# A change to a kernel

A Trainium2 kernel in raw Bass. Each change is traced through the code before it is run; then its result is given, and at the end why.

## The inputs

From the reference program:

~~~python
kernel_name = 'mk_audio_tower_d2_tok_audfeat512_r4_9948c1'
~~~

The reference program's inputs, by name, type and shape:

~~~text
x: float32 [4, 750, 23]
L0_tok_W: float32 [128, 115]
L0_tok_b: float32 [128]
L0_tok_gamma: float32 [128]
L0_tok_beta: float32 [128]
L0_attn_Wq: float32 [128, 128]
L0_attn_bq: float32 [128]
L0_attn_Wk: float32 [128, 128]
L0_attn_bk: float32 [128]
L0_attn_Wv: float32 [128, 128]
L0_attn_bv: float32 [128]
L0_attn_Wo: float32 [128, 128]
L0_attn_bo: float32 [128]
L0_ffn_Wq: float32 [1024, 128]
L0_ffn_bq: float32 [1024]
L0_ffn_keys: float32 [8, 2, 128, 64]
L0_ffn_w_down_embed: float32 [16384, 128]
L0_ffn_w_up_embed: float32 [16384, 128]
L1_attn_conv_w: float32 [128, 1, 3]
L1_attn_conv_b: float32 [128]
L1_attn_w_qkv: float32 [128, 384]
L1_attn_b_qkv: float32 [384]
L1_attn_w_o: float32 [128, 128]
L1_attn_b_o: float32 [128]
L1_ffn_Wg: float32 [128, 8]
L1_ffn_W1: float32 [8, 128, 512]
L1_ffn_b1: float32 [8, 512]
L1_ffn_W2: float32 [8, 512, 128]
L1_ffn_b2: float32 [8, 128]
~~~

## The kernel

This version passes the check below. Parts that the changes do not touch are left out, as marked.

~~~python
from contextlib import ExitStack
import concourse.bass as bass
from concourse import mybir
F32 = mybir.dt.float32
U32 = mybir.dt.uint32
ALU = mybir.AluOpType
ACT = mybir.ActivationFunctionType
AX = mybir.AxisListType
B, T_IN, D_IN = 4, 750, 23
CONTEXT = 5
T_REAL = T_IN - CONTEXT + 1
C = 128
ROWS = 125
TPB = 6
NT = B * TPB
T_PAD = ROWS * TPB
TOK = B * T_PAD
HALF = T_REAL // 2
H, DH = 8, 16
EPS = 1e-5
KEYS0 = 498
PAIRS0 = (KEYS0 - 2) // 2
KEYS0_PAD = 500
VW = DH + 1
PK_HEADS, PK_TOP = 8, 8
PK_ROWS = PK_HEADS * PK_TOP
RING = 16
NEG = -1.0e30
SCALE0 = DH ** -0.5
SCALE1 = C ** -0.5
EXPERTS, FF = 8, 512
FCH = EXPERTS * FF // C
GROUP = 500
TILES = H * TPB
PIECES = TILES // TPB
N_LOADS = 10
GELU_A, GELU_B = 0.7978845608028654, 0.044715
def audio_tower(nc, t):
    with ExitStack() as ctx:
        def sb(name, shape, dt=F32):
            return ctx.enter_context(nc.sbuf_tensor(name, shape, dt))
        def sem(name):
            return ctx.enter_context(nc.semaphore(name))
        h_tok = sb("h_tok", [ROWS, NT, C])
        xn_tok = sb("xn_tok", [ROWS, NT, C])
        xT = sb("xT", [C, TOK + ROWS])
        o_tok = sb("o_tok", [ROWS, B, TPB, C])
        v_b = sb("v_b", [ROWS, H, TPB, VW])
        QTb = sb("QTb", [C, T_PAD])
        KTb = sb("KTb", [C, T_PAD])
        att = sb("att", [C, 8 * T_PAD])
        arena = sb("arena", [C, 16384])
        q_slot = [sb(f"q_slot{s}", [DH, T_PAD]) for s in range(2)]
        k_slot = [sb(f"k_slot{s}", [DH, T_PAD]) for s in range(2)]
        ident = sb("ident", [C, C])
        iota8 = sb("iota8", [C, PK_TOP])
        ones_row = sb("ones_row", [1, ROWS])
        tokw = sb("tokw", [CONTEXT * D_IN, C])
        cols = sb("cols", [C, 64])
        a0w = sb("a0w", [C, 6, C])
# ... lines 61 to 70 left out
        m16 = sb("m16", [ROWS, 2, 16])
        negmax = sb("negmax", [ROWS, 3])
        recip = sb("recip", [ROWS, TPB])
        qhT = sb("qhT", [C, 4, ROWS])
# ... lines 75 to 82 left out
        r_ij = sb("r_ij", [ROWS, 2, 64])
        idx = [sb(f"idx{p}", [C, PK_ROWS], U32) for p in range(2)]
        w_next = sb("w_next", [ROWS, H, 8])
        w_cur = sb("w_cur", [ROWS, PK_ROWS])
        pk8 = sb("pk8", [ROWS, H])
        q_cur = sb("q_cur", [ROWS, C])
        xdot = sb("xdot", [ROWS, PK_ROWS])
        gl = sb("gl", [ROWS, 3, 2 * RING])
        vals = sb("vals", [ROWS, PK_ROWS])
        usum = sb("usum", [ROWS, C])
        lg = sb("lg", [ROWS, NT, EXPERTS])
        lg_m = sb("lg_m", [ROWS, NT])
        top_p = sb("top_p", [ROWS, NT, EXPERTS])
        p_i = sb("p_i", [ROWS, 2, NT])
        COL = dict(tok_b=0, gamma=1, beta=2, bq=3, bqs=4, bk=5, bks=6, conv=7, conv_b=10,
                   l1q=11, l1k=12, pkbq=13, b1=21, b2=53)
        def col(name, i=0):
            return cols[:, COL[name] + i:COL[name] + i + 1]
        psum = ctx.enter_context(nc.psum_tensor("psum", [C, 8 * 512], F32))
        bank = [psum[:, 512 * i:512 * i + 512] for i in range(8)]
        BANK_PT, BANK_O, BANK_X, BANK_Y, BANK_SUM = 2, 4, 5, 6, 7
        def A(at, n, p=C):
            return arena[0:p, at:at + n]
        q_dram = nc.dram_tensor("q_dram", [H, DH, T_PAD], F32, kind="Internal").ap()
        k_dram = nc.dram_tensor("k_dram", [H, DH, T_PAD], F32, kind="Internal").ap()
        loaded_tok = sem("loaded_tok")
        loaded_all = sem("loaded_all")
        loaded_ffn = sem("loaded_ffn")
        arrived = sem("arrived")
        go_pe = sem("go_pe")
        go_act = sem("go_act")
# ... lines 114 to 118 left out
        dve_to_act = sem("dve_to_act")
        dve_self = sem("dve_self")
        q_used = sem("q_used")
        k_used = sem("k_used")
        qk_here = sem("qk_here")
        qk_stored = sem("qk_stored")
        slot_loaded = [sem(f"slot_loaded{s}") for s in range(2)]
        slot_free = [sem(f"slot_free{s}") for s in range(2)]
        s_ready = sem("s_ready")
        s_free = sem("s_free")
        s_masked = sem("s_masked")
        s_max = sem("s_max")
        s_rest = sem("s_rest")
        e_ready = sem("e_ready")
        p_ready = sem("p_ready")
        t_ready = sem("t_ready")
        pt_ready = sem("pt_ready")
        o_ready = sem("o_ready")
        o_free = sem("o_free")
        qh_ready = sem("qh_ready")
# ... lines 139 to 146 left out
        gathered = [sem(f"gathered{c}") for c in range(4)]
        ring_free = [sem(f"ring_free{c}") for c in range(4)]
        vals_ready = sem("vals_ready")
        up_ready = sem("up_ready")
        usum_ready = sem("usum_ready")
        usum_free = sem("usum_free")
        memory_done = sem("memory_done")
        z_ready = sem("z_ready")
# ... lines 155 to 157 left out
        stored = sem("stored")
        patches = A(0, B * T_REAL, CONTEXT * D_IN).rearrange("p (b n) -> p b n", b=B)
        yT = A(3000, TOK)
        cosT, sinT = A(6000, T_PAD), A(6750, T_PAD)
        mask0 = A(7500, TPB * KEYS0_PAD, ROWS).rearrange("p (i n) -> p i n", i=TPB)
        rot_q, rot_k = ([A(at, T_PAD), A(at + T_PAD, T_PAD)] for at in (10500, 12500))
        xc = A(12000, KEYS0_PAD)
        G = arena[:, :].rearrange("p (k r d) -> p k r d", k=4, r=RING)
        w1 = A(0, FCH * C).rearrange("p (m c) -> p m c", m=FCH)
        w2 = A(4096, FCH * C).rearrange("p (m c) -> p m c", m=FCH)
        wT = [A(8192, TOK), A(11192, TOK)]
        xs = A(14192, 2 * 2 * 4 * C, ROWS).rearrange("p (j i g c) -> p j i g c", j=2, i=2, g=4)
        def T(k, p=ROWS, n=T_PAD):
            return att[0:p, T_PAD * k:T_PAD * k + n]
        sm0 = [T(k) for k in range(3)]
        w_a, w_b = T(0), [T(1), T(2)]
        pr = [T(3 + k) for k in range(3)]
        pt = [T(6), T(7)]
        xn_b = att[0:ROWS, 0:TPB * C].rearrange("p (i c) -> p i c", i=TPB)
        xTb, conv_t, conv_x = T(2, C), T(3, C), T(4, C)
        oT = [T(0, C, GROUP), T(1, C, GROUP)]
        g_act = [[T(2 * m + i, C, GROUP) for i in range(2)] for m in range(2)]
        g_sum = [T(4 + m, C, GROUP) for m in range(2)]
        yT_ffn = T(6, C, GROUP)
        visible = [sum(1 for s in range(T_REAL) if s <= ROWS * i + ROWS - 1 and not (s >= 4 and s % 3 == 1))
                   for i in range(TPB)]
        chunks0 = [-(-v // ROWS) for v in visible]
        def n_chunks(layer, n):
            return chunks0[n % TPB] if layer == 0 else TPB
        def mix_steps(k):
            return [(i, k - PIECES * i - 4) for i in range(TPB) if 0 <= k - PIECES * i - 4 <= 8]
        STEPS = TILES + 5
        def rank_step(k):
            return divmod(k, PIECES) if k < TILES else (None, None)
        block = ctx.enter_context(nc.Block())
        @block.sync
        def _(sp):
            for k in range(CONTEXT):
                sp.dma_start(patches[D_IN * k:D_IN * (k + 1), :, :],
                             t["x"][:, :, k:k + T_REAL]).then_inc(loaded_tok, 16)
            sp.dma_start(tokw[:, :], t["tok_W"]).then_inc(loaded_tok, 16)
            sp.dma_start(cols[:, :], t["cols"]).then_inc(loaded_tok, 16)
            sp.dma_start(ident[:, :], t["ident"]).then_inc(loaded_tok, 16)
            loads = ((a0w[:, :, :], t["a0w"]), (rows1[:, :, :], t["rows1"]),
                     (cosT, t["cosT"]), (sinT, t["sinT"]), (mask0, t["mask0"]), (iota8[:, :], t["iota8"]),
                     (pkwq[:, :], t["pkwq"]), (pkkeys[:, :], t["pkkeys"]),
                     (a1w[:, :, :], t["a1w"]), (wg[:, :], t["Wg"]))
# ... lines 205 to 207 left out
            def heads():
# ... lines 209 to 214 left out
                for h in range(H):
# ... lines 216 to 218 left out
                    sp.dma_start(q_slot[s][:, :], q_dram[h]).then_inc(slot_loaded[s], 16)
                    sp.dma_start(k_slot[s][:, :], k_dram[h]).then_inc(slot_loaded[s], 16)
            with sp.Fori(0, 2 * B - 1):
                heads()
# ... lines 223 to 229 left out
            for b in range(B):
# ... lines 231 to 233 left out
                sp.dma_start(t["out"][b, full:T_REAL, :],
                             h_tok[0:T_REAL - full, TPB * b + TPB - 1, :]).then_inc(stored, 16)
            sp.wait_ge(stored, 16 * 2 * B)
        @block.tensor
        def _(pe):
            def meet():
                pe.drain().then_inc(arrived, 1)
                pe.wait_ge(go_pe, 1)
                pe.sem_inc(go_pe, -1)
            def norm_transpose():
                for j in range(NT // 4):
                    pe.wait_ge(dve_ready, 1)
                    pe.sem_inc(dve_ready, -1)
                    for k in range(4):
                        ins = pe.transpose(bank[j][:, ROWS * k:ROWS * (k + 1)], xn_tok[:, 4 * j + k, :],
                                           ident[0:ROWS, 0:ROWS])
                    ins.then_inc(mm_ready, 1)
            def scores(layer, n):
                h, i = divmod(n, TPB)
                s = h % 2
                if i == 0:
                    pe.wait_ge(slot_loaded[s], 32)
                    pe.sem_inc(slot_loaded[s], -32)
                lhsT = q_slot[s][:, ROWS * i:ROWS * (i + 1)]
                if layer == 0:
                    w = ROWS * chunks0[i]
                    pe.matmul(bank[n % 2][0:ROWS, 0:w], lhsT, k_slot[s][:, 0:w],
                              start=True, stop=True).then_inc(s_ready, 1)
                else:
                    pe.wait_ge(s_free, 1)
                    pe.sem_inc(s_free, -1)
                    pe.matmul(bank[0][0:ROWS, :], lhsT, k_slot[s][:, 0:512], start=True, stop=True)
                    pe.matmul(bank[1][0:ROWS, 0:T_REAL - 512], lhsT, k_slot[s][:, 512:T_REAL],
                              start=True, stop=True).then_inc(s_ready, 1)
            def transposes(layer, n):
                if n:
                    pe.wait_ge(pt_ready, 1)
                    pe.sem_inc(pt_ready, -1)
                pe.wait_ge(p_ready, 1)
                pe.sem_inc(p_ready, -1)
                for c in range(n_chunks(layer, n)):
                    if layer == 0:
                        dst = bank[BANK_PT + n % 2][0:ROWS, ROWS * c:ROWS * (c + 1)]
                    else:
                        dst = bank[BANK_PT + c // 3][0:ROWS, ROWS * (c % 3):ROWS * (c % 3 + 1)]
                    ins = pe.transpose(dst, pr[n % 3][:, ROWS * c:ROWS * (c + 1)], ident[0:ROWS, 0:ROWS])
                ins.then_inc(t_ready, 1)
            def values(layer, n):
                h, i = divmod(n, TPB)
                if n == TILES - 1:
                    pe.wait_ge(pt_ready, 1)
                    pe.sem_inc(pt_ready, -1)
                if i == 0:
                    pe.wait_ge(o_free, 1)
                    pe.sem_inc(o_free, -1)
                last = n_chunks(layer, n) - 1
                for c in range(last + 1):
                    ins = pe.matmul(bank[BANK_O][0:ROWS, VW * i:VW * (i + 1)],
                                    pt[n % 2][:, ROWS * c:ROWS * (c + 1)], v_b[:, h, c, :],
                                    start=(c == 0), stop=(c == last))
                if i == TPB - 1:
                    ins.then_inc(o_ready, 1)
            def pk_queries(g, n):
                pe.wait_ge(scores_free, 1)
                pe.sem_inc(scores_free, -1)
                for hh in range(4):
                    ins = pe.matmul(bank[BANK_X][:, ROWS * hh:ROWS * (hh + 1)],
                                    pkwq[:, C * (4 * g + hh):C * (4 * g + hh + 1)], xT[:, bass.ds(n * ROWS, ROWS)],
                                    start=True, stop=True)
                ins.then_inc(qh_ready, 1)
            def pk_scores(g):
                pe.wait_ge(qh_here, 1)
                pe.sem_inc(qh_here, -1)
                for c, bk in ((0, BANK_Y), (1, BANK_X)):
                    for hh in range(4):
                        h = 4 * g + hh
                        ins = pe.matmul(bank[bk][0:ROWS, C * hh:C * (hh + 1)], qhT[64 * c:64 * (c + 1), hh, :],
                                        pkkeys[64 * c:64 * (c + 1), C * h:C * (h + 1)], start=True, stop=True)
                ins.then_inc(scores_ready, 1)
            def pk_sum(c):
                if c == 0:
                    pe.wait_ge(usum_free, 1)
                    pe.sem_inc(usum_free, -1)
                pe.wait_ge(up_ready, 1)
                pe.sem_inc(up_ready, -1)
                for r in range(RING // 4):
                    ins = pe.matmul(bank[BANK_SUM][0:ROWS, :], ident[0:ROWS, 0:ROWS],
                                    G[0:ROWS, c, 4 * r:4 * r + 4, C:2 * C],
                                    start=(c == 0 and r == 0), stop=(c == 3 and r == RING // 4 - 1))
                ins.then_inc(ring_free[c] if c < 3 else usum_ready, 1)
            def pk_rank_piece(r, n):
                if r in (0, 2):
                    pk_queries(r // 2, n)
                if r in (1, 3):
                    pk_scores(r // 2)
            def steps(layer, b=None):
                if layer is not None:
                    scores(layer, 0)
                for k in range(STEPS):
                    if layer == 1 and k + 1 < TILES:
                        scores(1, k + 1)
                    if b is not None:
                        i, r = rank_step(k)
                        if i is not None:
                            pk_rank_piece(r, b * TPB + (i + 1))
                        for _, u in mix_steps(k):
                            if u in (3, 4, 7, 8):
                                pk_sum({3: 0, 4: 1, 7: 2, 8: 3}[u])
                    if layer is not None and 1 <= k <= TILES:
                        transposes(layer, k - 1)
                    if layer == 0 and k + 1 < TILES:
                        scores(0, k + 1)
                    if layer is not None and 2 <= k <= TILES + 1:
                        values(layer, k - 2)
            def attention_out(w_o, b_row):
                def out_mm(j):
                    pe.wait_ge(act_ready_pe, 1)
                    pe.sem_inc(act_ready_pe, -1)
                    if j >= 2:
                        pe.wait_ge(dve_ready, 1)
                        pe.sem_inc(dve_ready, -1)
                    for k in range(4):
                        dst = bank[2 + j % 2][0:ROWS, C * k:C * (k + 1)]
                        pe.matmul(dst, oT[j % 2][:, ROWS * k:ROWS * (k + 1)], w_o, start=True, stop=False)
                        ins = pe.matmul(dst, ones_row[:, :], b_row, start=False, stop=True)
                    ins.then_inc(mm_ready_v, 1)
                for j in range(NT // 4):
                    for k in range(4):
                        b, i = divmod(4 * j + k, TPB)
                        ins = pe.transpose(bank[j % 2][:, ROWS * k:ROWS * (k + 1)],
                                           o_tok[:, b, i, :], ident[0:ROWS, 0:ROWS])
                    ins.then_inc(mm_ready, 1)
                    if j:
                        out_mm(j - 1)
                out_mm(NT // 4 - 1)
                pe.wait_ge(dve_ready, 2)
                pe.sem_inc(dve_ready, -2)
                meet()
# ... lines 372 to 464 left out
                def hidden(m):
                    for i in range(2):
                        pe.matmul(bank[2 * (m % 2) + i][:, 0:GROUP], w1[:, m, :],
                                  wT[i][:, bass.ds(g * GROUP, GROUP)], start=True, stop=True).then_inc(z_ready, 1)
# ... lines 469 to 487 left out
        def _(act):
            def meet():
                act.drain().then_inc(arrived, 1)
                act.wait_ge(go_act, 1)
                act.sem_inc(go_act, -1)
            def norm_part(to_pe=False):
                act.wait_ge(dve_to_act, 1)
                act.sem_inc(dve_to_act, -1)
                act.activation(std[0:ROWS, :], std[0:ROWS, :], ACT.Sqrt).then_inc(act_ready, 1)
                for j in range(NT // 4):
                    act.wait_ge(mm_ready, 1)
                    act.sem_inc(mm_ready, -1)
                    ins = act.copy(xT[:, GROUP * j:GROUP * (j + 1)], bank[j][:, 0:GROUP])
                    if to_pe:
                        ins.then_inc(act_ready_pe, 1)
            def exp0(n):
                w = ROWS * chunks0[n % TPB]
                act.wait_ge(s_masked, 1)
                act.sem_inc(s_masked, -1)
                act.activation(pr[n % 3][:, 0:w], sm0[n % 3][:, 0:w], ACT.Exp,
                               bias=negmax[:, n % 3:n % 3 + 1], scale=-1.0).then_inc(p_ready, 1)
            def exp_all(n):
                act.wait_ge(s_max, 1)
                act.sem_inc(s_max, -1)
                act.activation(pr[n % 3][:, 0:T_REAL], psum[0:ROWS, 0:T_REAL], ACT.Exp,
                               bias=negmax[:, n % 3:n % 3 + 1], scale=SCALE1).then_inc(s_free, 1)
            def exp_rest(n):
                act.wait_ge(s_rest, 1)
                act.sem_inc(s_rest, -1)
                act.activation(w_b[n % 2][:, 0:T_REAL], w_b[n % 2][:, 0:T_REAL], ACT.Exp,
                               bias=negmax[:, n % 3:n % 3 + 1], scale=SCALE1).then_inc(e_ready, 1)
            def move(layer, n):
                act.wait_ge(t_ready, 1)
                act.sem_inc(t_ready, -1)
                if layer == 0:
                    w = ROWS * chunks0[n % TPB]
                    act.copy(pt[n % 2][:, 0:w], bank[BANK_PT + n % 2][0:ROWS, 0:w]).then_inc(pt_ready, 1)
                else:
                    both = psum[0:ROWS, 512 * BANK_PT:512 * (BANK_PT + 2)].rearrange("p (a n) -> p a n", a=2)
                    act.copy(pt[n % 2].rearrange("p (a n) -> p a n", a=2),
                             both[:, :, 0:375]).then_inc(pt_ready, 1)
            def pk_queries(g):
                act.wait_ge(qh_ready, 1)
                act.sem_inc(qh_ready, -1)
                for hh in range(4):
                    ins = act.activation(qhT[:, hh, :], bank[BANK_X][:, ROWS * hh:ROWS * (hh + 1)],
                                         ACT.Identity, bias=col("pkbq", 4 * g + hh))
                ins.then_inc(qh_here, 1)
            def pk_exp():
                act.wait_ge(exp_in, 1)
                act.sem_inc(exp_in, -1)
                act.activation(w_next[:, :, :], w_next[:, :, :], ACT.Exp).then_inc(exp_out, 1)
            def pk_tanh():
                act.wait_ge(tanh_in, 1)
                act.sem_inc(tanh_in, -1)
                act.activation(gl[:, 2, :], gl[:, 0, :], ACT.Tanh, scale=GELU_A).then_inc(tanh_out, 1)
            def pk_up(c):
                if c % 2 == 0:
                    act.wait_ge(vals_ready, 1)
                    act.sem_inc(vals_ready, -1)
                for r in range(RING):
                    up = G[0:ROWS, c, r, C:2 * C]
                    k = RING * c + r
                    ins = act.activation(up, up, ACT.Copy, scale=vals[:, k:k + 1])
                ins.then_inc(up_ready, 1)
            def pk_rank_piece(r):
                if r in (0, 2):
                    pk_queries(r // 2)
                if r == 5:
                    pk_exp()
            def steps(layer, memory=False):
                for k in range(STEPS):
                    if layer == 0:
                        if k < TILES:
                            exp0(k)
                        if 1 <= k <= TILES:
                            move(0, k - 1)
                    if layer == 1:
                        if 1 <= k <= TILES:
                            exp_rest(k - 1)
                        if 2 <= k <= TILES + 1:
                            move(1, k - 2)
                        if k < TILES:
                            exp_all(k)
                    if memory:
                        for _, u in mix_steps(k):
                            if u in (1, 5):
                                pk_tanh()
                        i, r = rank_step(k)
                        if i is not None:
                            pk_rank_piece(r)
                        for _, u in mix_steps(k):
                            if u in (2, 3, 6, 7):
                                pk_up({2: 0, 3: 1, 6: 2, 7: 3}[u])
            def attention_out():
                for j in range(NT // 4):
                    act.wait_ge(mm_ready, 1)
                    act.sem_inc(mm_ready, -1)
                    act.copy(oT[j % 2], bank[j % 2][:, 0:GROUP]).then_inc(act_ready_pe, 1)
                meet()
            act.wait_ge(loaded_tok, 16 * 8)
            for j in range(2 * B):
                b, f = divmod(j, 2)
                at = T_PAD * b + HALF * f
                act.wait_ge(mm_ready, 1)
                act.sem_inc(mm_ready, -1)
                act.activation(yT[:, at:at + HALF], bank[j][:, 0:HALF], ACT.Relu,
                               bias=col("tok_b")).then_inc(act_ready, 1)
            act.wait_ge(dve_to_act, 1)
            act.sem_inc(dve_to_act, -1)
# ... lines 598 to 612 left out
            def project1():
# ... lines 614 to 617 left out
                act.sem_inc(mm_ready, -1)
                act.copy(xTb[:, 0:GROUP], bank[0][:, 0:GROUP])
                act.copy(xTb[:, GROUP:T_PAD], bank[1][:, 0:T_PAD - GROUP]).then_inc(act_ready, 1)
                act.wait_ge(mm_ready, 1)
                act.sem_inc(mm_ready, -1)
                for w, (dst, bias) in enumerate(((QTb, col("l1q")), (KTb, col("l1k")))):
                    for f in range(2):
                        ins = act.activation(dst[:, 375 * f:375 * (f + 1)], bank[2 + 2 * w + f][:, 0:375],
                                             ACT.Identity, bias=bias)
                ins.then_inc(qk_here, 1)
                meet()
            act.sem_inc(s_free, 1)
            for r in range(6):
                pk_rank_piece(r)
            steps(None, True)
            meet()
            project1()
            with act.Fori(1, B):
                steps(1, True)
                meet()
                project1()
# ... lines 639 to 643 left out
            act.sem_inc(dve_to_act, -1)
            act.activation(lg[:, :, :], lg[:, :, :], ACT.Exp).then_inc(act_ready, 1)
            for j in range(NT // 4):
                for i in range(2):
# ... lines 648 to 652 left out
            with act.Fori(0, TOK // GROUP):
                for m in range(FCH):
                    for i in range(2):
                        act.wait_ge(z_ready, 1)
                        act.sem_inc(z_ready, -1)
                        act.activation(g_act[m % 2][i], bank[2 * (m % 2) + i][:, 0:GROUP], ACT.Gelu,
                                       bias=col("b1", m)).then_inc(g_ready, 1)
            meet()
        @block.vector
        def _(dve):
            def settle(ins):
                ins.then_inc(dve_self, 1)
                dve.wait_ge(dve_self, 1)
                dve.sem_inc(dve_self, -1)
            def meet():
                settle(dve.drain())
                dve.wait_ge(arrived, 2)
                dve.sem_inc(arrived, -2)
                dve.sem_inc(go_pe, 1)
                dve.sem_inc(go_act, 1)
            def norm_part():
# ... lines 674 to 678 left out
                settle(ins)
                dve.tensor_scalar(std[0:ROWS, :], mv[0:ROWS, :, 1], EPS, None, ALU.add).then_inc(dve_to_act, 1)
                dve.wait_ge(act_ready, 1)
                dve.sem_inc(act_ready, -1)
                settle(dve.reciprocal(rstd[0:ROWS, :], std[0:ROWS, :]))
                for n in range(NT):
                    ins = dve.tensor_scalar(xn_tok[:, n, :], h_tok[:, n, :], mv[0:ROWS, n, 0:1],
                                            rstd[0:ROWS, n:n + 1], ALU.subtract, ALU.mult)
                    if n % 4 == 3:
                        ins.then_inc(dve_ready, 1)
            def mask_and_max(n):
                i = n % TPB
                w = ROWS * chunks0[i]
                dve.wait_ge(s_ready, 1)
                dve.sem_inc(s_ready, -1)
                dve.tensor_tensor_reduce(sm0[n % 3][:, 0:w], bank[n % 2][0:ROWS, 0:w], mask0[:, i, 0:w],
                                         -SCALE0, -NEG, ALU.add, ALU.min,
                                         negmax[:, n % 3:n % 3 + 1]).then_inc(s_masked, 1)
            def top16(n):
                s_n = psum[0:ROWS, 0:T_REAL]
                top = m16[:, n % 2, :]
                dve.wait_ge(s_ready, 1)
                dve.sem_inc(s_ready, -1)
                settle(dve.max(top[:, 0:8], s_n))
                dve.match_replace(w_a[:, 0:T_REAL], top[:, 0:8], s_n, NEG).then_inc(dve_self, 1)
                dve.tensor_scalar(negmax[:, n % 3:n % 3 + 1], top[:, 0:1], -SCALE1, None,
                                  ALU.mult).then_inc(s_max, 1)
                dve.wait_ge(dve_self, 1)
                dve.sem_inc(dve_self, -1)
                settle(dve.max(top[:, 8:16], w_a[:, 0:T_REAL]))
                dve.match_replace(w_b[n % 2][:, 0:T_REAL], top[:, 8:16], w_a[:, 0:T_REAL],
                                  NEG).then_inc(s_rest, 1)
            def keep16(n):
                dve.wait_ge(e_ready, 1)
                dve.sem_inc(e_ready, -1)
                p_n = pr[n % 3][:, 0:T_REAL]
                dve.tensor_tensor(p_n, p_n, w_b[n % 2][:, 0:T_REAL], ALU.subtract).then_inc(p_ready, 1)
            def head_out(b, h):
                o = bank[BANK_O][0:ROWS, 0:TPB * VW].rearrange("p (i w) -> p i w", i=TPB)
                dve.wait_ge(o_ready, 1)
                dve.sem_inc(o_ready, -1)
                dve.sem_inc(slot_free[h % 2], 1)
                settle(dve.reciprocal(recip[:, :], o[:, :, DH]))
                dve.tensor_tensor(
                    o_tok[:, bass.ds(b, 1), :, DH * h:DH * (h + 1)].rearrange("p a i d -> p (a i) d"),
                    o[:, :, 0:DH], recip[:, :].unsqueeze(2).to_broadcast([ROWS, TPB, DH]),
                    ALU.mult).then_inc(o_free, 1)
            def pk_rank_half(g):
                dve.wait_ge(scores_ready, 1)
                dve.sem_inc(scores_ready, -1)
                at = [(c, 4 * g + hh, bank[bk][0:ROWS, C * hh:C * (hh + 1)])
                      for c, bk in ((0, BANK_Y), (1, BANK_X)) for hh in range(4)]
                for c, h, s in at:
                    ins = dve.max(s8[:, c, h, :], s)
                settle(ins)
                for c, h, s in at:
                    ins = dve.max_index(i8[:, c, h, :], s8[:, c, h, :], s)
                ins.then_inc(scores_free, 1)
            def pk_pairs():
                settle(dve.tensor_tensor(
                    pair_s[:, :, :].rearrange("p h (i j) -> p h i j", i=8),
                    s8[:, 0, :, :].unsqueeze(3).to_broadcast([ROWS, H, 8, 8]),
                    s8[:, 1, :, :].unsqueeze(2).to_broadcast([ROWS, H, 8, 8]), ALU.add))
                dve.tensor_copy(i8f[:, :, :, :], i8[:, :, :, :])
                for h in range(PK_HEADS):
                    ins = dve.max(best[:, h, :], pair_s[:, h, :])
                settle(ins)
                for h in range(PK_HEADS):
                    ins = dve.max_index(pos[:, h, :], best[:, h, :], pair_s[:, h, :])
                settle(ins)
            def pk_rows(parity):
                flat = pos[:, :, :].rearrange("p h k -> p (h k)")
                dve.tensor_scalar(pos_ij[:, 0, :], flat, 3, None, ALU.logical_shift_right)
                dve.tensor_scalar(pos_ij[:, 1, :], flat, 7, None, ALU.bitwise_and).then_inc(dve_self, 1)
                dve.tensor_tensor(w_next[:, :, :], best[:, :, :], best[:, :, 0:1].to_broadcast([ROWS, H, 8]),
                                  ALU.subtract).then_inc(exp_in, 1)
                dve.wait_ge(dve_self, 1)
                dve.sem_inc(dve_self, -1)
                for c in range(2):
# ... lines 758 to 767 left out
                dve.scalar_tensor_tensor(idx[parity][0:ROWS, :], r_ij[:, 0, :], float(C), r_ij[:, 1, :],
                                         ALU.mult, ALU.add).then_inc(idx_ready, 1)
            def pk_softmax():
                dve.wait_ge(exp_out, 1)
                dve.sem_inc(exp_out, -1)
                settle(dve.tensor_reduce(pk8[:, :], w_next[:, :, :], AX.X, ALU.add))
                settle(dve.reciprocal(pk8[:, :], pk8[:, :]))
                settle(dve.tensor_tensor(w_next[:, :, :], w_next[:, :, :],
                                         pk8[:, :].unsqueeze(2).to_broadcast([ROWS, H, 8]), ALU.mult))
            def pk_rank_piece(r, parity):
                if r in (1, 3):
                    pk_rank_half(r // 2)
                if r == 4:
                    pk_pairs()
                if r == 5:
                    pk_rows(parity)
                if r == 6:
                    pk_softmax()
            def pk_keep(n):
                dve.tensor_copy(w_cur[:, :], w_next[:, :, :].rearrange("p h k -> p (h k)"))
                settle(dve.tensor_copy(q_cur[:, :], xn_tok[:, bass.ds(n, 1), :].rearrange("p a c -> p (a c)")))
            def pk_dots(c, n):
                dve.wait_ge(gathered[c], n * 256 + 256)
                down = G[0:ROWS, c, :, 0:C]
                settle(dve.tensor_tensor(down, down, q_cur[:, :].unsqueeze(1).to_broadcast([ROWS, RING, C]),
                                         ALU.mult))
                settle(dve.tensor_reduce(xdot[:, RING * c:RING * (c + 1)], down, AX.X, ALU.add))
            def pk_gelu_in(k):
                x = xdot[:, 2 * RING * k:2 * RING * (k + 1)]
                settle(dve.tensor_tensor(gl[:, 0, :], x, x, ALU.mult))
                settle(dve.tensor_scalar(gl[:, 1, :], gl[:, 0, :], GELU_B, 1.0, ALU.mult, ALU.add))
                dve.tensor_tensor(gl[:, 0, :], gl[:, 1, :], x, ALU.mult).then_inc(tanh_in, 1)
            def pk_gelu_out(k):
                half = slice(2 * RING * k, 2 * RING * (k + 1))
                dve.wait_ge(tanh_out, 1)
                dve.sem_inc(tanh_out, -1)
                settle(dve.scalar_tensor_tensor(gl[:, 1, :], gl[:, 2, :], 1.0, xdot[:, half], ALU.add, ALU.mult))
                dve.scalar_tensor_tensor(vals[:, half], gl[:, 1, :], 0.5, w_cur[:, half],
                                         ALU.mult, ALU.mult).then_inc(vals_ready, 1)
            def pk_add(n):
                dve.wait_ge(usum_ready, 1)
                dve.sem_inc(usum_ready, -1)
                dve.sem_inc(ring_free[3], 1)
                settle(dve.tensor_reduce(usum[:, :], bank[BANK_SUM][0:ROWS, :].rearrange("p (r c) -> p c r", r=4),
                                         AX.X, ALU.add))
                h_n = h_tok[:, bass.ds(n, 1), :].rearrange("p a c -> p (a c)")
                dve.tensor_tensor(h_n, h_n, usum[:, :], ALU.add).then_inc(usum_free, 1)
            def pk_mix_piece(u, n):
                if u == 0:
                    pk_keep(n)
                if u in (0, 1, 4, 5):
                    pk_dots({0: 0, 1: 1, 4: 2, 5: 3}[u], n)
                if u in (1, 5):
                    pk_gelu_in(u // 4)
                if u in (2, 6):
                    pk_gelu_out(u // 4)
                if u == 8:
                    pk_add(n)
            def steps(layer, b_att=None, b_mem=None):
                for k in range(STEPS):
                    if layer is not None:
                        if k < TILES:
                            (mask_and_max, top16)[layer](k)
                        if layer == 1 and 1 <= k <= TILES:
                            keep16(k - 1)
                        if k >= TPB + 2 and (k - 2) % TPB == 0:
                            head_out(b_att, (k - 2) // TPB - 1)
                    if b_mem is not None:
                        mixes = mix_steps(k)
                        for i, u in mixes:
                            pk_mix_piece(u, b_mem * TPB + i)
                        i, r = rank_step(k)
                        if i is not None:
                            pk_rank_piece(r, (i + 1) % 2)
            def attention_out():
                for j in range(NT // 4):
                    dve.wait_ge(mm_ready_v, 1)
                    dve.sem_inc(mm_ready_v, -1)
                    hj = h_tok[:, 4 * j:4 * j + 4, :]
                    dve.tensor_tensor(hj, hj, bank[2 + j % 2][0:ROWS, :].rearrange("p (k c) -> p k c", k=4),
                                      ALU.add).then_inc(dve_ready, 1)
                meet()
            dve.memset(yT.rearrange("p (b n) -> p b n", b=B)[:, :, T_REAL:T_PAD], 0.0)
            dve.memset(ones_row[:, :], 1.0)
            dve.memset(v_b[:, :, :, :], 1.0)
            dve.memset(xT[:, TOK:TOK + ROWS], 0.0)
            for k in range(3):
                dve.memset(pr[k][:, T_REAL:T_PAD], 0.0)
            for j in range(2 * B):
                b, f = divmod(j, 2)
# ... lines 858 to 863 left out
            settle(dve.bn_aggr(bn[:, 0:2], stats[:, 0:2 * B, :].rearrange("p j s -> p (j s)")))
            dve.tensor_scalar(bn[:, 2:3], bn[:, 1:2], EPS, None, ALU.add).then_inc(dve_to_act, 1)
            dve.wait_ge(act_ready, 1)
            dve.sem_inc(act_ready, -1)
# ... lines 868 to 870 left out
            settle(dve.tensor_tensor(bn[:, 6:7], col("beta"), bn[:, 5:6], ALU.subtract))
            dve.tensor_scalar(yT, yT, bn[:, 4:5], bn[:, 6:7], ALU.mult, ALU.add).then_inc(dve_ready, 1)
            for j in range(NT // 4):
                dve.wait_ge(mm_ready_v, 1)
# ... lines 875 to 878 left out
            meet()
            def rotate(bk, rot, bias, bias_sw):
                for f in range(2):
                    half = slice(375 * f, 375 * (f + 1))
                    dve.scalar_tensor_tensor(rot[0][:, half], bank[bk + f][:, 0:375], bias, cosT[:, half],
                                             ALU.add, ALU.mult)
                    ins = dve.scalar_tensor_tensor(rot[1][:, half], bank[bk + 2 + f][:, 0:375], bias_sw,
                                                   sinT[:, half], ALU.add, ALU.mult)
                settle(ins)
            def seen(a):
                return a[:, 2:2 + 3 * PAIRS0].rearrange("p (g r) -> p g r", r=3)[:, :, 0:2]
            def packed(a):
                return a[:, 2:KEYS0].rearrange("p (g r) -> p g r", r=2)
# ... lines 892 to 897 left out
            with dve.Fori(0, B) as b:
# ... lines 899 to 903 left out
                rotate(0, rot_q, col("bq"), col("bqs"))
                dve.tensor_tensor(QTb[:, :], *rot_q, ALU.add).then_inc(q_used, 1)
                dve.wait_ge(mm_ready_v, 1)
                dve.sem_inc(mm_ready_v, -1)
# ... lines 908 to 917 left out
            def project1(b):
                def h_i(i):
                    return h_tok[:, bass.ds(b * TPB + i, 1), :].rearrange("p a c -> p (a c)")
# ... lines 921 to 926 left out
                dve.tensor_scalar(std[0:ROWS, 0:TPB], mv[0:ROWS, 0:TPB, 1], EPS, None,
                                  ALU.add).then_inc(dve_to_act, 1)
                dve.wait_ge(act_ready, 1)
                dve.sem_inc(act_ready, -1)
# ... lines 931 to 936 left out
                dve.sem_inc(act_ready, -1)
                n = T_REAL
                settle(dve.tensor_scalar(conv_t, xTb, col("conv", 1), col("conv_b"), ALU.mult, ALU.add))
                settle(dve.scalar_tensor_tensor(conv_t[:, 1:n], xTb[:, 0:n - 1], col("conv", 0),
                                                conv_t[:, 1:n], ALU.mult, ALU.add))
                settle(dve.scalar_tensor_tensor(conv_t[:, 0:n - 1], xTb[:, 1:n], col("conv", 2),
                                                conv_t[:, 0:n - 1], ALU.mult, ALU.add))
                dve.tensor_tensor(conv_x, xTb, conv_t, ALU.add).then_inc(dve_ready, 1)
                dve.wait_ge(mm_ready_v, 1)
                dve.sem_inc(mm_ready_v, -1)
                for f in range(2):
                    dve.tensor_copy(v_b[:, :, 3 * f:3 * f + 3, 0:DH].rearrange("p h c d -> p c h d"),
                                    bank[6 + f][0:ROWS, 0:3 * C].rearrange("p (c h d) -> p c h d", c=3, h=H))
                meet()
                for k in range(3):
                    ins = dve.memset(pr[k][:, T_REAL:T_PAD], 0.0)
                settle(ins)
            dve.sem_inc(scores_free, 1)
            dve.sem_inc(usum_free, 1)
            for c in range(4):
                dve.sem_inc(ring_free[c], 1)
            for p in range(2):
                ins = dve.memset(idx[p][:, :], 0)
            settle(ins)
            for r in range(7):
                pk_rank_piece(r, 0)
            steps(None, None, 0)
            meet()
            project1(0)
# ... lines 966 to 1007 left out
            with dve.Fori(0, TOK // GROUP) as g:
                for m in range(FCH):
                    dve.wait_ge(g_ready, 2)
                    dve.sem_inc(g_ready, -2)
                    dve.tensor_tensor(g_sum[m % 2], g_act[m % 2][0], g_act[m % 2][1], ALU.add).then_inc(gs_ready, 1)
                dve.wait_ge(mm_ready_v, 1)
                dve.sem_inc(mm_ready_v, -1)
                dve.tensor_scalar(yT_ffn, bank[4][:, 0:GROUP], bn[:, 7:8], None, ALU.add).then_inc(dve_ready, 1)
                dve.wait_ge(mm_ready_v, 1)
                dve.sem_inc(mm_ready_v, -1)
# ... lines 1018 to 1022 left out
        def _(pool):
            with pool.Fori(0, NT // 2):
                for p in range(2):
                    pool.wait_ge(idx_ready, 1)
                    pool.sem_inc(idx_ready, -1)
                    for c in range(4):
                        pool.wait_ge(ring_free[c], 1)
                        pool.sem_inc(ring_free[c], -1)
                        for r in range(RING):
# ... lines 1032 to 1074 left out
def kernel(**inputs):
    import concourse.bacc as bacc
    from concourse.bass_utils import run_bass_kernel_spmd
    arrays = {f"in_{k}": v for k, v in layouts(inputs).items()}
    nc = bacc.Bacc("TRN2", target_bir_lowering=False, num_devices=1)
    t = {k.removeprefix("in_"): nc.dram_tensor(k, v.shape, mybir.dt.from_np(v.dtype), kind="ExternalInput").ap()
         for k, v in arrays.items()}
    t["out"] = nc.dram_tensor("out", (B, T_REAL, C), F32, kind="ExternalOutput").ap()
    audio_tower(nc, t)
    r = run_bass_kernel_spmd(nc, [arrays], core_ids=[0])
    return r.results[0]["out"]
~~~

## The check

Each version is built for the chip and then run in the instruction-level simulator with its race detector on. The run must end, and the outputs must be finite and agree with the reference within bounds. A version can fail by a data race, a semaphore race, a deadlock, NaN or inf, wrong values, a read of memory that it has not written, or a refusal by the build. The simulator fills memory that was never written with NaN and refuses most reads of bytes that still belong to an earlier tile. The race detector takes semaphore waits and drains, with what follows from them, as order. Queue order serves between TensorE's matmuls and transposes, except in the row-tile case below; on another engine it does not order a compute instruction's write after an earlier compute instruction's read, whatever the distance. It also counts as data races, when nothing orders them, two engines on one PSUM bank and 32-partition quadrant, reads included; two matmuls from different row tiles of one tiling mode into one bank and quadrant; and two Pool instructions in which different Q7 cores both read or both write the same 16 partitions, the cores being counted from each operand's start partition. A wait on an engine's compute instruction covers its earlier compute instructions. Most reads of SBUF or PSUM bytes last written under another tensor's name are refused, padding included.

## Change 1, to the kernel above

~~~diff
--- before.py
+++ after.py
@@ -48,7 +48,7 @@
         v_b = sb("v_b", [ROWS, H, TPB, VW])
         QTb = sb("QTb", [C, T_PAD])
         KTb = sb("KTb", [C, T_PAD])
-        att = sb("att", [C, 8 * T_PAD])
+        att = sb("att", [C, 9 * T_PAD])
         arena = sb("arena", [C, 16384])
         q_slot = [sb(f"q_slot{s}", [DH, T_PAD]) for s in range(2)]
         k_slot = [sb(f"k_slot{s}", [DH, T_PAD]) for s in range(2)]
@@ -89,7 +89,6 @@
         xdot = sb("xdot", [ROWS, PK_ROWS])
         gl = sb("gl", [ROWS, 3, 2 * RING])
         vals = sb("vals", [ROWS, PK_ROWS])
-        usum = sb("usum", [ROWS, C])
         lg = sb("lg", [ROWS, NT, EXPERTS])
         lg_m = sb("lg_m", [ROWS, NT])
         top_p = sb("top_p", [ROWS, NT, EXPERTS])
@@ -101,6 +100,8 @@
         psum = ctx.enter_context(nc.psum_tensor("psum", [C, 8 * 512], F32))
         bank = [psum[:, 512 * i:512 * i + 512] for i in range(8)]
         BANK_PT, BANK_O, BANK_X, BANK_Y, BANK_SUM = 2, 4, 5, 6, 7
+        s0_bank = [bank[k] for k in (0, 1, 7)]
+        sum_bank = bank[BANK_SUM][0:ROWS, 0:C]
         def A(at, n, p=C):
             return arena[0:p, at:at + n]
         q_dram = nc.dram_tensor("q_dram", [H, DH, T_PAD], F32, kind="Internal").ap()
@@ -126,6 +127,7 @@
         slot_free = [sem(f"slot_free{s}") for s in range(2)]
         s_ready = sem("s_ready")
         s_free = sem("s_free")
+        s_here = sem("s_here")
         s_masked = sem("s_masked")
         s_max = sem("s_max")
         s_rest = sem("s_rest")
@@ -170,7 +172,8 @@
         def T(k, p=ROWS, n=T_PAD):
             return att[0:p, T_PAD * k:T_PAD * k + n]
         sm0 = [T(k) for k in range(3)]
-        w_a, w_b = T(0), [T(1), T(2)]
+        s1 = [T(0), T(8)]
+        w_b = [T(1), T(2)]
         pr = [T(3 + k) for k in range(3)]
         pt = [T(6), T(7)]
         xn_b = att[0:ROWS, 0:TPB * C].rearrange("p (i c) -> p i c", i=TPB)
@@ -185,8 +188,8 @@
         def n_chunks(layer, n):
             return chunks0[n % TPB] if layer == 0 else TPB
         def mix_steps(k):
-            return [(i, k - PIECES * i - 4) for i in range(TPB) if 0 <= k - PIECES * i - 4 <= 8]
-        STEPS = TILES + 5
+            return [(i, k - PIECES * i - 4) for i in range(TPB) if 0 <= k - PIECES * i - 4 <= 9]
+        STEPS = TILES + 6
         def rank_step(k):
             return divmod(k, PIECES) if k < TILES else (None, None)
         block = ctx.enter_context(nc.Block())
@@ -257,7 +260,7 @@
                 lhsT = q_slot[s][:, ROWS * i:ROWS * (i + 1)]
                 if layer == 0:
                     w = ROWS * chunks0[i]
-                    pe.matmul(bank[n % 2][0:ROWS, 0:w], lhsT, k_slot[s][:, 0:w],
+                    pe.matmul(s0_bank[n % 3][0:ROWS, 0:w], lhsT, k_slot[s][:, 0:w],
                               start=True, stop=True).then_inc(s_ready, 1)
                 else:
                     pe.wait_ge(s_free, 1)
@@ -311,16 +314,14 @@
                                         pkkeys[64 * c:64 * (c + 1), C * h:C * (h + 1)], start=True, stop=True)
                 ins.then_inc(scores_ready, 1)
             def pk_sum(c):
-                if c == 0:
-                    pe.wait_ge(usum_free, 1)
-                    pe.sem_inc(usum_free, -1)
+                pe.wait_ge(usum_free, 1)
+                pe.sem_inc(usum_free, -1)
                 pe.wait_ge(up_ready, 1)
                 pe.sem_inc(up_ready, -1)
-                for r in range(RING // 4):
-                    ins = pe.matmul(bank[BANK_SUM][0:ROWS, :], ident[0:ROWS, 0:ROWS],
-                                    G[0:ROWS, c, 4 * r:4 * r + 4, C:2 * C],
-                                    start=(c == 0 and r == 0), stop=(c == 3 and r == RING // 4 - 1))
-                ins.then_inc(ring_free[c] if c < 3 else usum_ready, 1)
+                for r in range(RING):
+                    ins = pe.matmul(sum_bank, ident[0:ROWS, 0:ROWS], G[0:ROWS, c, r, C:2 * C],
+                                    start=(r == 0), stop=(r == RING - 1))
+                ins.then_inc(usum_ready, 1)
             def pk_rank_piece(r, n):
                 if r in (0, 2):
                     pk_queries(r // 2, n)
@@ -329,6 +330,8 @@
             def steps(layer, b=None):
                 if layer is not None:
                     scores(layer, 0)
+                if layer == 0:
+                    scores(layer, 1)
                 for k in range(STEPS):
                     if layer == 1 and k + 1 < TILES:
                         scores(1, k + 1)
@@ -341,8 +344,8 @@
                                 pk_sum({3: 0, 4: 1, 7: 2, 8: 3}[u])
                     if layer is not None and 1 <= k <= TILES:
                         transposes(layer, k - 1)
-                    if layer == 0 and k + 1 < TILES:
-                        scores(0, k + 1)
+                    if layer == 0 and k + 2 < TILES:
+                        scores(0, k + 2)
                     if layer is not None and 2 <= k <= TILES + 1:
                         values(layer, k - 2)
             def attention_out(w_o, b_row):
@@ -509,8 +512,13 @@
             def exp_all(n):
                 act.wait_ge(s_max, 1)
                 act.sem_inc(s_max, -1)
-                act.activation(pr[n % 3][:, 0:T_REAL], psum[0:ROWS, 0:T_REAL], ACT.Exp,
-                               bias=negmax[:, n % 3:n % 3 + 1], scale=SCALE1).then_inc(s_free, 1)
+                act.activation(pr[n % 3][:, 0:T_REAL], s1[n % 2][:, 0:T_REAL], ACT.Exp,
+                               bias=negmax[:, n % 3:n % 3 + 1], scale=SCALE1)
+            def copy_scores(n):
+                act.wait_ge(s_ready, 1)
+                act.sem_inc(s_ready, -1)
+                act.copy(s1[n % 2][:, 0:T_REAL], psum[0:ROWS, 0:T_REAL]).then_inc(s_here, 1)
+                act.sem_inc(s_free, 1)
             def exp_rest(n):
                 act.wait_ge(s_rest, 1)
                 act.sem_inc(s_rest, -1)
@@ -556,6 +564,8 @@
                 if r == 5:
                     pk_exp()
             def steps(layer, memory=False):
+                if layer == 1:
+                    copy_scores(0)
                 for k in range(STEPS):
                     if layer == 0:
                         if k < TILES:
@@ -569,6 +579,8 @@
                             move(1, k - 2)
                         if k < TILES:
                             exp_all(k)
+                        if k + 1 < TILES:
+                            copy_scores(k + 1)
                     if memory:
                         for _, u in mix_steps(k):
                             if u in (1, 5):
@@ -691,23 +703,20 @@
                 w = ROWS * chunks0[i]
                 dve.wait_ge(s_ready, 1)
                 dve.sem_inc(s_ready, -1)
-                dve.tensor_tensor_reduce(sm0[n % 3][:, 0:w], bank[n % 2][0:ROWS, 0:w], mask0[:, i, 0:w],
+                dve.tensor_tensor_reduce(sm0[n % 3][:, 0:w], s0_bank[n % 3][0:ROWS, 0:w], mask0[:, i, 0:w],
                                          -SCALE0, -NEG, ALU.add, ALU.min,
                                          negmax[:, n % 3:n % 3 + 1]).then_inc(s_masked, 1)
             def top16(n):
-                s_n = psum[0:ROWS, 0:T_REAL]
+                s_n, w_n = s1[n % 2][:, 0:T_REAL], w_b[n % 2][:, 0:T_REAL]
                 top = m16[:, n % 2, :]
-                dve.wait_ge(s_ready, 1)
-                dve.sem_inc(s_ready, -1)
+                dve.wait_ge(s_here, 1)
+                dve.sem_inc(s_here, -1)
                 settle(dve.max(top[:, 0:8], s_n))
-                dve.match_replace(w_a[:, 0:T_REAL], top[:, 0:8], s_n, NEG).then_inc(dve_self, 1)
                 dve.tensor_scalar(negmax[:, n % 3:n % 3 + 1], top[:, 0:1], -SCALE1, None,
                                   ALU.mult).then_inc(s_max, 1)
-                dve.wait_ge(dve_self, 1)
-                dve.sem_inc(dve_self, -1)
-                settle(dve.max(top[:, 8:16], w_a[:, 0:T_REAL]))
-                dve.match_replace(w_b[n % 2][:, 0:T_REAL], top[:, 8:16], w_a[:, 0:T_REAL],
-                                  NEG).then_inc(s_rest, 1)
+                settle(dve.match_replace(w_n, top[:, 0:8], s_n, NEG))
+                settle(dve.max(top[:, 8:16], w_n))
+                dve.match_replace(w_n, top[:, 8:16], w_n, NEG).then_inc(s_rest, 1)
             def keep16(n):
                 dve.wait_ge(e_ready, 1)
                 dve.sem_inc(e_ready, -1)
@@ -804,14 +813,12 @@
                 settle(dve.scalar_tensor_tensor(gl[:, 1, :], gl[:, 2, :], 1.0, xdot[:, half], ALU.add, ALU.mult))
                 dve.scalar_tensor_tensor(vals[:, half], gl[:, 1, :], 0.5, w_cur[:, half],
                                          ALU.mult, ALU.mult).then_inc(vals_ready, 1)
-            def pk_add(n):
+            def pk_add(c, n):
                 dve.wait_ge(usum_ready, 1)
                 dve.sem_inc(usum_ready, -1)
-                dve.sem_inc(ring_free[3], 1)
-                settle(dve.tensor_reduce(usum[:, :], bank[BANK_SUM][0:ROWS, :].rearrange("p (r c) -> p c r", r=4),
-                                         AX.X, ALU.add))
+                dve.sem_inc(ring_free[c], 1)
                 h_n = h_tok[:, bass.ds(n, 1), :].rearrange("p a c -> p (a c)")
-                dve.tensor_tensor(h_n, h_n, usum[:, :], ALU.add).then_inc(usum_free, 1)
+                dve.tensor_tensor(h_n, h_n, sum_bank, ALU.add).then_inc(usum_free, 1)
             def pk_mix_piece(u, n):
                 if u == 0:
                     pk_keep(n)
@@ -821,20 +828,22 @@
                     pk_gelu_in(u // 4)
                 if u in (2, 6):
                     pk_gelu_out(u // 4)
-                if u == 8:
-                    pk_add(n)
             def steps(layer, b_att=None, b_mem=None):
                 for k in range(STEPS):
                     if layer is not None:
                         if k < TILES:
                             (mask_and_max, top16)[layer](k)
+                    if b_mem is not None:
+                        for i, u in mix_steps(k):
+                            if u in (4, 5, 8, 9):
+                                pk_add({4: 0, 5: 1, 8: 2, 9: 3}[u], b_mem * TPB + i)
+                    if layer is not None:
                         if layer == 1 and 1 <= k <= TILES:
                             keep16(k - 1)
                         if k >= TPB + 2 and (k - 2) % TPB == 0:
                             head_out(b_att, (k - 2) // TPB - 1)
                     if b_mem is not None:
-                        mixes = mix_steps(k)
-                        for i, u in mixes:
+                        for i, u in mix_steps(k):
                             pk_mix_piece(u, b_mem * TPB + i)
                         i, r = rank_step(k)
                         if i is not None:
~~~

### Trace

1. The hunks in order.
 - `att` grows from 8 to 9 `T_PAD` slots; `usum` (128 floats) goes.
 - `s0_bank` = banks 0, 1, 7; `sum_bank` = bank 7, columns 0..127.
 - New semaphore `s_here`; `s1 = [T(0), T(8)]` replaces `w_a`.
 - `mix_steps` admits u = 9; `STEPS` is 54.
 - PE layer 0: scores use `s0_bank[n % 3]` and run two ahead.
 - `pk_sum(c)` takes `usum_free` each time and sums 16 blocks into `sum_bank`; it increments only `usum_ready`.
 - ACT: `copy_scores` moves PSUM scores to `s1`, then `act.sem_inc(s_free, 1)`; `exp_all` reads `s1` and increments nothing.
 - DVE: `top16` works on `s1` and `w_b` in SBUF; `pk_add(c, n)` runs at u = 4, 5, 8, 9, before `keep16`.

2. Space and last steps. Growth is 3000 - 512 bytes per partition, and the total cannot be formed because declarations are left out. For tile i = 5, u = 9 falls at k = 40 + 4 + 9 = 53, the last of 54 steps. `head_out` still ends at k = 50, h = 7, since 53 - 2 = 51 is no multiple of 6. Nothing is cut off.

3. Layer 0: can scores n overwrite a bank still being read? Scores 0 and 1 go first; step k issues `transposes(k - 1)` and then scores k + 2. Scores 3 (bank 0) come at k = 1 after `transposes(0)`, whose `pe.wait_ge(p_ready, 1)` follows `exp0(0)`, which followed mask 0. In the middle, scores 20 (bank 7) follow `transposes(17)`. The last are scores 47 at k = 45, after `transposes(44)`. `sm0`, `negmax` and `pr` also have period 3: mask n waits for scores n, which follow transposes n - 3, so `exp0(n - 3)` and the PE read of `pr` are done. The distance is exact, and closed by `p_ready`.

4. Layer 0 slots: head h loads after `slot_free` of h - 2. Its `head_out` is at DVE step 6h - 4, while scores 6h are wanted at PE step 6h - 2. `values(6h - 7)` at PE step 6h - 5 supplies `o_ready`, so there is no cycle. How the layer-0 projection leaves bank 7 before scores 2 is in left-out lines; no guess is made. The printed memory work runs with layer `None` or 1, so bank 7 is not shared between scores and sums within printed calls.

5. `pk_sum` and `pk_add`. `usum_free` starts at 1 by `dve.sem_inc(usum_free, 1)`. Sum 0 (u = 3) takes it; add 0 (u = 4) returns it; sum 1 (u = 4), add 1 (u = 5), sum 2 (u = 7), add 2 (u = 8), sum 3 (u = 8), add 3 (u = 9). The value ends at 1. Does DVE read bank 7 while PE writes it? The `usum_ready` wait precedes each read, and the attached `.then_inc(usum_free, 1)` precedes the next write. Successive adds to `h_n` are ordered by that same round trip. One PSUM and one SBUF input is legal on VectorE.

6. `ring_free[c]` is now raised by `dve.sem_inc` after `dve.wait_ge(usum_ready, 1)`. The matmuls that read the upper half are then complete, and the lower half was read under `settle`. This bare increment depends only on things already waited for, so it closes.

7. The removed `settle` in `pk_add`: did it order `pk_keep`'s write of `w_cur` after `pk_gelu_out`'s read at u = 6? `pk_rank_half` at r = 3 coincides with u = 7 and settles, and the `usum_ready` wait at u = 8 reaches back through `vals_ready`, `up_ready` and the sums. Closed without the removed line.

8. Deadlock in layer 1: at step k DVE needs `copy_scores(k)` from ACT step k - 1, which needs scores k from PE step k - 1. `pk_add` at u needs the sum of PE step k - 1; sum 1 at u = 4 needs add 0, which DVE issues before `keep16`. ACT's `exp_rest(k - 1)` needs `top16(k - 1)`. All edges point to an earlier step or an earlier place in the step.

9. SBUF buffers of layer 1. `copy_scores(n + 2)` overwrites `s1[n % 2]`. ACT has by then waited for `s_max(n + 1)`, which follows `s_here(n + 1)`, attached to a copy issued after `exp_all(n)`; so that read is covered. DVE's reads end before `s_rest(n)`, waited for by `exp_rest(n)`. `keep16` reads `pr` after `e_ready`, whose `exp_rest(n)` is later on ACT than `exp_all(n)`. The in-place `match_replace` on `w_n` follows a settled max, and the first settle of `top16` orders the write of `w_n` after `keep16(n - 2)`.

10. PSUM banks 0 and 1 in layer 1. `act.copy(s1[n % 2][:, 0:T_REAL], psum[0:ROWS, 0:T_REAL]).then_inc(s_here, 1)` reads both; then stands `act.sem_inc(s_free, 1)`. Does the increment wait for the copy? The removed form was `.then_inc(s_free, 1)` on the reading activation itself. The Trainium skill's PSUM page states that a sequencer-only instruction waits for earlier ones to be dispatched, not completed, and that a trailing increment is no completion signal; it must sit on the engine instruction or a drain. No drain or ACT wait stands between the two lines.

11. First trip: `s_free` is 1 from the start; PE takes it and writes scores 0. ACT waits for `s_ready`, starts copying 746 columns and raises `s_free` at once. PE step 0 opens with `scores(1, 1)`, whose only new wait is `pe.wait_ge(s_free, 1)` (slot 0 was already taken at i = 0). It writes bank 0 while ACT may still read it. Is there another edge? `s_here(0)` reaches DVE only, and PE's first wait on its results is `transposes(0)` in step 1, after these matmuls.

12. Middle trip, n = 20: scores 21 follow `transposes(18)`, which waits for keep 18 and so for `exp_rest(18)` on ACT step 19, earlier than copy 20 at the end of that step. Nothing covers copy 20 either. The last pair, copy 46 against scores 47, is the same. The same bank and quadrants are touched by two engines, so this is both a write-after-read and a bank conflict. The semaphore itself is clean: PE's decrement precedes the matmul whose `s_ready` ACT awaits before raising it again.

13. Forecast: layer 0 and the memory sums hold. The one fault is the free signal for banks 0 and 1, raised without completion of the copy on every layer-1 tile. A data race is expected at scores 1 of the first layer-1 batch. The remaining doubt is whether the detector credits the bare increment with the copy before it.

Verdict before the run: it fails with a data race (chance of passing: 17 in 100).

### Result

The version failed with a data race.

~~~text
PsumBankConflict: PSUM bank conflict (core 0): PE WRITE(psum) and the earlier Activation READ(psum) both use PSUM bank 0, partitions 0-31, and nothing orders them: the earlier instruction is Activation instruction #884 and engine PE is only synchronized with Activation instructions through #883.
Prior Instruction I-5872 : ACT TensorCopy out=[dt.float32@att_set:[[6750, 125], [1, 746]]] in=[dt.float32@psum_set:[[4096, 125], [1, 746]]]  update:S[s_here]++1
Current Instruction I-1720 :  PE Matmult out=[dt.float32@psum_set:[[4096, 125], [1, 512]]] in=[dt.float32@k_slot0_set:[[750, 16], [1, 512]], dt.float32@q_slot0_set+125:[[750, 16], [1, 125]]] start_tensor_calc=True stop_tensor_calc=True tile_size=(32, 128) tile_position=(0, 0) 
~~~

## Trying a fix

Steps 10 and 11 found it: I-5872 is copy 0 (#884), I-1720 the bank-0 matmul of scores 1; `act.sem_inc(s_free, 1)` carries only #883. The release must follow copy completion. DVE already waits for `s_here`, so its increment after that wait supplies the edge.

~~~diff
--- before.py
+++ after.py
@@ -519,5 +519,4 @@
                 act.sem_inc(s_ready, -1)
                 act.copy(s1[n % 2][:, 0:T_REAL], psum[0:ROWS, 0:T_REAL]).then_inc(s_here, 1)
-                act.sem_inc(s_free, 1)
             def exp_rest(n):
                 act.wait_ge(s_rest, 1)
@@ -712,4 +711,5 @@
                 dve.wait_ge(s_here, 1)
                 dve.sem_inc(s_here, -1)
+                dve.sem_inc(s_free, 1)
                 settle(dve.max(top[:, 0:8], s_n))
                 dve.tensor_scalar(negmax[:, n % 3:n % 3 + 1], top[:, 0:1], -SCALE1, None,
~~~

Scores n + 1 now follow copy n through `s_here`, the DVE wait and `s_free`, for both banks. One increment per tile remains, so the count carries over between batches. The new dependence is on the start of DVE step n, whose predecessors need only PE step n - 1 or earlier, so no cycle appears. Its increment also follows PE's decrement. The residual risk is a second fault hidden in later layer-1 work or left-out lines. Chance of passing: 88 in 100.

The patched version passed the check.

The pass confirms that a release by VectorE after its `s_here` wait orders the copy before the next scores; it does not test the two edits separately, and the patched version was not run on a chip. The patch cures the fault. It orders somewhat more than the copy alone: scores n + 1 now also wait until VectorE has issued its step n - 1 and reached `top16(n)`. The rest of the change is kept.

## Why change 1 failed

The Trainium skill's PSUM page gives the deciding rule: a sequencer-only instruction, semaphore operations among them, waits only for the dispatch of earlier instructions. Before the change `.then_inc(s_free, 1)` sat on the reading `exp_all` activation itself, so its completion freed the banks.

A chip could be harmed too: the page records that a TensorE write beside a ScalarE read in one bank and quadrant raises `PSUM_COLLISION` and mostly corrupts the read.

The trace in hindsight. Steps 10 and 11 decided it and hold: the bare increment after the copy, then scores 1 passing on it with no other edge.

Recounted and correct: scores 21 at PE step 20, after `transposes(18)` of step 19; last mix step 8·5 + 4 + 9 = 53. Step 12 is inexact in putting copy 20 at the end of ACT step 19: it ends only the attention part, and the memory piece `pk_up(3)` follows it. PE waits for that piece in `pk_sum(3)` of step 20, after scores 21, so copy 20 is still uncovered.

Step 13's doubt is settled: the detector did not credit the bare increment with the copy before it. The patched version keeps the layer-0 rotation and the memory sums, so the check accepts them there. The pass also covers what steps 2 and 4 left open on omitted lines: the space total and the layer-0 projection's release of bank 7.

To carry over. When a change moves a PSUM read to another instruction, check that the semaphore freeing the bank is raised by the completion of that instruction, of a later compute instruction on its engine or of a drain, or after such a drain or a wait on one of these. A bare `sem_inc` on the reading engine with no such wait and no drain before it gives only dispatch order.
